# A change to a kernel

A Trainium2 kernel in Tile. Each change is traced through the code before it is run; then its result is given, and at the end why.

## The kernel

This version passes the check below.

~~~python
from contextlib import ExitStack
import numpy as np
import concourse.bacc as bacc
import concourse.bass as bass
import concourse.tile as tile
from concourse import mybir
from concourse._compat import with_exitstack
from concourse.bass_utils import run_bass_kernel_spmd
from concourse.masks import make_causal_mask, make_identity
FP = mybir.dt.float32
I32 = mybir.dt.int32
AF = mybir.ActivationFunctionType
ALU = mybir.AluOpType
AX = mybir.AxisListType
PSUM = bass.MemoryType.PSUM
P = 128
D = 256
KD = D // P
S = 512
NT = S // P
FF = 704
FH = FF // 2
NFC = (FF + P - 1) // P
HEADS = 16
HD = D // HEADS
HPT = P // HD
RANK = 16
SLOTS = 1024
NS = SLOTS // P
HID = 1024
NH = HID // P
DECAY = 0.99
LN_EPS = 1e-5
NORM_EPS = 1e-12
QBLK = 16
SHRINK = 1.0 - 2.0**-22
ROUND = 1.5 * 2.0**22
EXPONENT = 0x7F800000
STAGES = ("ffn", "retention", "ffn", "moe", "attention", "moe")
@with_exitstack
def macaron(ctx: ExitStack, tc: tile.TileContext, a: dict, out: bass.AP):
    nc = tc.nc
    B = out.shape[0]
    const = ctx.enter_context(tc.tile_pool(name="const", bufs=1))
    xres = ctx.enter_context(tc.tile_pool(name="xres", bufs=1))
    small = ctx.enter_context(tc.tile_pool(name="small", bufs=4))
    psum = ctx.enter_context(tc.tile_pool(name="psum", bufs=1, space=PSUM))
    def bank(name):
        return psum.tile([P, 512], FP, tag="one", name=name, bufs=4)
    def banks(name):
        return psum.tile([P, 2, 512], FP, tag="two", name=name, bufs=2)
    xs = []
    for b in range(B):
        xb = xres.tile([P, NT, D], FP, tag=f"x{b}", name=f"x{b}")
        xs.append(xb)
    def load_x(b):
        nc.sync.dma_start(out=xs[b], in_=a["L0_attn_x"][b].rearrange("(c p) d -> p c d", p=P))
    def weight(name, shape, src):
        t = const.tile(shape, FP, tag=name, name=name)
        nc.sync.dma_start(out=t, in_=src)
        return t
    def rows(src):
        return src.rearrange("(c p) d -> p c d", p=P)
    ident = const.tile([P, P], FP, tag="ident", name="ident")
    make_identity(nc, ident)
    causal = const.tile([P, P], FP, tag="causal", name="causal")
    make_causal_mask(nc, causal, mask_val=-1e30)
    neghalf = const.tile([P, NS], FP, tag="neghalf", name="neghalf")
    nc.gpsimd.memset(neghalf, -0.5)
    load_x(0)
    def power(src, n, name):
        r = small.tile([P, NS], FP, tag="power", name=name)
        nc.gpsimd.tensor_tensor(out=r[:, :n], in0=src, in1=neghalf[:, :n], op=ALU.pow)
        return r[:, :n]
    def moments(b, name):
        st = small.tile([P, NT, 6], FP, tag="st", name=f"st_{name}")
        mv = small.tile([P, NT, 2], FP, tag="mv", name=f"mv_{name}")
        for c in range(NT):
            nc.vector.bn_stats(out=st[:, c, :], in_=xs[b][:, c, :])
            nc.vector.bn_aggr(out=mv[:, c, :], in_=st[:, c, :])
        ve = small.tile([P, NT], FP, tag="ve", name=f"ve_{name}")
        nc.vector.tensor_scalar(ve, mv[:, :, 1], LN_EPS, None, ALU.add)
        return mv, power(ve, NT, f"rstd_{name}")
    def centred(dst, b, mv, scale):
        for c in range(NT):
            nc.vector.tensor_scalar(
                dst[:, c, :], xs[b][:, c, :], mv[:, c, 0:1], scale[:, c : c + 1], ALU.subtract, ALU.mult
            )
    def tokens_to_columns(dst, src, name, scale=None, copy=None):
        for d in range(KD):
            ps = bank(f"tr_{name}_{d}")
            for c in range(NT):
                nc.tensor.transpose(ps[:, c * P : (c + 1) * P], src[:, c, d * P : (d + 1) * P], ident)
            if scale is None:
                nc.scalar.copy(dst[:, d, :], ps)
            else:
                nc.vector.tensor_scalar(dst[:, d, :], ps, scale[:, d : d + 1], None, ALU.mult)
    def layernorm_columns(pool, b, name):
        mv, rstd = moments(b, name)
        y = pool.tile([P, NT, D], FP, tag="y", name=f"y_{name}")
        centred(y, b, mv, rstd)
        yT = pool.tile([P, KD, S], FP, tag="yT", name=f"yT_{name}")
        tokens_to_columns(yT, y, name)
        return yT
    def quantise(pool, v, name):
        w = v.shape[1]
        n = w // QBLK
        v3 = v.rearrange("p (n k) -> p n k", k=QBLK)
        amax = pool.tile([P, n], FP, tag=f"amax{n}", name=f"amax_{name}")
        nc.vector.tensor_reduce(amax, v3, AX.X, ALU.max, apply_absolute_value=True)
        scale = pool.tile([P, n], FP, tag=f"scale{n}", name=f"scale_{name}")
        nc.vector.tensor_scalar(scale, amax, 1.0 / 6.0, 1e-12, ALU.mult, ALU.max)
        rec = pool.tile([P, n], FP, tag=f"rec{n}", name=f"rec_{name}")
        nc.vector.reciprocal(rec, scale)
        nc.vector.tensor_scalar(rec, rec, SHRINK, None, ALU.mult)
        nc.vector.tensor_tensor(v3, v3, rec.unsqueeze(2).to_broadcast([P, n, QBLK]), ALU.mult)
        e = pool.tile([P, w], FP, tag=f"e{n}", name=f"e_{name}")
        nc.vector.tensor_scalar(e.bitcast(I32), v.bitcast(I32), EXPONENT, None, ALU.bitwise_and)
        nc.vector.tensor_scalar(e, e, 1.0, None, ALU.max)
        nc.vector.scalar_tensor_tensor(v, e, ROUND, v, ALU.mult, ALU.add)
        nc.vector.scalar_tensor_tensor(v, e, -ROUND, v, ALU.mult, ALU.add)
        nc.vector.tensor_tensor(v3, v3, scale.unsqueeze(2).to_broadcast([P, n, QBLK]), ALU.mult)
    w_in = const.tile([P, KD, 2 * FF], FP, tag="w_in", name="w_in")
    w_dn = const.tile([P, NFC, D], FP, tag="w_dn", name="w_dn")
    seT = const.tile([P, KD, SLOTS], FP, tag="seT", name="seT")
    lora = {}
    with tc.tile_pool(name="prep", bufs=1) as prep:
        nw = 2 * FF // P
        full, rest = FF // P, FF % P
        gu = prep.tile([P, nw, D], FP, tag="gu", name="gu")
        wg, wu = a["L0_ffn_w_gate"], a["L0_ffn_w_up"]
        nc.sync.dma_start(out=gu[:, :full, :], in_=rows(wg[: full * P]))
        nc.sync.dma_start(out=gu[:rest, full, :], in_=wg[full * P :])
        nc.sync.dma_start(out=gu[rest:, full, :], in_=wu[: P - rest])
        nc.sync.dma_start(out=gu[:, full + 1 :, :], in_=rows(wu[P - rest :]))
        dn = prep.tile([P, KD, FF], FP, tag="dn", name="dn")
        nc.sync.dma_start(out=dn, in_=rows(a["L0_ffn_w_down"]))
        for b in range(1, B):
            load_x(b)
        Wq = weight("Wq", [P, KD, D], rows(a["L0_attn_Wq"]))
        Wk = weight("Wk", [P, KD, D], rows(a["L0_attn_Wk"]))
        Wv = weight("Wv", [P, KD, D], rows(a["L0_attn_Wv"]))
        Wo = weight("Wo", [P, KD, D], rows(a["L0_attn_Wo"]))
        bq = weight("bq", [P, KD], a["L0_attn_bq"].rearrange("(c p) -> p c", p=P))
        bk = weight("bk", [P, KD], a["L0_attn_bk"].rearrange("(c p) -> p c", p=P))
        decT = weight("decT", [P, P], a["decay_T"])
        dec0 = weight("dec0", [P, P], a["decay_first"])
        decl = weight("decl", [P, 1], a["decay_last"])
        hmask = weight("hmask", [P, HPT], a["head_mask"])
        gx = weight("gx", [P, KD], a["L1_ffn_gamma_x"].rearrange("(c p) -> p c", p=P))
        gs = weight("gs", [P, KD], a["L1_ffn_gamma_slot"].rearrange("(c p) -> p c", p=P))
        w1 = weight("w1", [P, KD, HID], rows(a["L1_ffn_w1"]))
        w2 = weight("w2", [P, NH, D], rows(a["L1_ffn_w2"]))
        se = prep.tile([P, NS, D], FP, tag="se", name="se")
        nc.sync.dma_start(out=se, in_=a["L1_ffn_slot_embeds"].rearrange("c p d -> p c d"))
        quantise(prep, gu.rearrange("p c d -> p (c d)"), "gu")
        for c in range(nw):
            ps = bank(f"gut_{c}")
            for d in range(KD):
                nc.tensor.transpose(ps[:, d * P : (d + 1) * P], gu[:, c, d * P : (d + 1) * P], ident)
            nc.scalar.copy(
                w_in[:, :, c * P : (c + 1) * P], ps[:, : KD * P].rearrange("p (d n) -> p d n", d=KD)
            )
        quantise(prep, dn.rearrange("p c d -> p (c d)"), "dn")
        for c in range(NFC):
            k = min(P, FF - c * P)
            ps = bank(f"dnt_{c}")
            for d in range(KD):
                nc.tensor.transpose(ps[:k, d * P : (d + 1) * P], dn[:, d, c * P : c * P + k], ident)
            nc.scalar.copy(w_dn[:k, c, :], ps[:k, :D])
        for n in "qkvo":
            wT = prep.tile([P, KD, D], FP, tag="wT", name=f"wT_{n}", bufs=2)
            nc.sync.dma_start(out=wT, in_=rows(a[f"L1_attn_w{n}"]))
            la = prep.tile([RANK, D], FP, tag="la", name=f"la_{n}", bufs=2)
            nc.sync.dma_start(out=la, in_=a[f"L1_attn_a{n}"])
            lb = prep.tile([RANK, D], FP, tag="lb", name=f"lb_{n}", bufs=2)
            nc.sync.dma_start(out=lb, in_=a[f"L1_attn_b{n}"])
            eff = const.tile([P, KD, D], FP, tag=f"eff{n}", name=f"eff{n}")
            ps = bank(f"lora_{n}")
            for d in range(KD):
                nc.tensor.matmul(
                    ps[:, d * D : (d + 1) * D], la[:, d * P : (d + 1) * P], lb, start=True, stop=True
                )
            nc.vector.scalar_tensor_tensor(
                eff, ps.rearrange("p (c d) -> p c d", c=KD), 1.0 / RANK, wT, ALU.mult, ALU.add
            )
            lora[n] = eff
        ss = prep.tile([P, NS], FP, tag="ss", name="ss")
        sq = prep.tile([P, D], FP, tag="sq", name="sq")
        for c in range(NS):
            nc.scalar.activation(sq, se[:, c, :], AF.Square, accum_out=ss[:, c : c + 1])
        nc.vector.tensor_scalar(ss, ss, NORM_EPS**2, None, ALU.max)
        rn = power(ss, NS, "rn_se")
        for c in range(NS):
            nc.vector.tensor_scalar(
                se[:, c, :], se[:, c, :], rn[:, c : c + 1], float(D) ** 0.5, ALU.mult, ALU.mult
            )
        for h in range(NS // NT):
            tokens_to_columns(
                seT[:, :, h * S : (h + 1) * S], se[:, h * NT : (h + 1) * NT, :], f"se{h}", scale=gs
            )
    def ffn(tag):
        with tc.tile_pool(name=f"ffn{tag}", bufs=2) as pool:
            for b in range(B):
                nm = f"f{tag}_{b}"
                mv, rstd = moments(b, nm)
                y = pool.tile([P, NT, D], FP, tag="y", name=f"y_{nm}")
                centred(y, b, mv, rstd)
                quantise(pool, y.rearrange("p c d -> p (c d)"), f"x_{nm}")
                yT = pool.tile([P, KD, S], FP, tag="yT", name=f"yT_{nm}")
                tokens_to_columns(yT, y, nm)
                for g in range(NT // 2):
                    h = pool.tile([P, 2, FF], FP, tag="h", name=f"h_{nm}_{g}")
                    for c in range(2):
                        t = 2 * g + c
                        for f in range(2):
                            gate = bank(f"gate_{nm}_{t}_{f}")
                            up = bank(f"up_{nm}_{t}_{f}")
                            for ps, off in ((gate, 0), (up, FF)):
                                for d in range(KD):
                                    nc.tensor.matmul(
                                        ps[:, :FH],
                                        yT[:, d, t * P : (t + 1) * P],
                                        w_in[:, d, off + f * FH : off + (f + 1) * FH],
                                        start=(d == 0),
                                        stop=(d == KD - 1),
                                    )
                            sil = pool.tile([P, FH], FP, tag="sil", name=f"sil_{nm}_{t}_{f}")
                            nc.scalar.activation(sil, gate[:, :FH], AF.Silu)
                            nc.vector.tensor_tensor(h[:, c, f * FH : (f + 1) * FH], sil, up[:, :FH], ALU.mult)
                    quantise(pool, h.rearrange("p c f -> p (c f)"), f"h_{nm}_{g}")
                    hT = pool.tile([P, NFC, 2 * P], FP, tag="hT", name=f"hT_{nm}_{g}")
                    for f in range(NFC):
                        k = min(P, FF - f * P)
                        ps = bank(f"hTp_{nm}_{g}_{f}")
                        for c in range(2):
                            nc.tensor.transpose(ps[:k, c * P : (c + 1) * P], h[:, c, f * P : f * P + k], ident)
                        nc.scalar.copy(hT[:k, f, :], ps[:k, : 2 * P])
                    ps = bank(f"dn_{nm}_{g}")
                    for c in range(2):
                        for f in range(NFC):
                            k = min(P, FF - f * P)
                            nc.tensor.matmul(
                                ps[:, c * D : (c + 1) * D],
                                hT[:k, f, c * P : (c + 1) * P],
                                w_dn[:k, f, :],
                                start=(f == 0),
                                stop=(f == NFC - 1),
                            )
                    xv = xs[b][:, 2 * g : 2 * g + 2, :]
                    nc.vector.scalar_tensor_tensor(
                        xv, ps.rearrange("p (c d) -> p c d", c=2), 0.5, xv, ALU.mult, ALU.add
                    )
    def project(dst_bank, yT, w, o):
        for d in range(KD):
            nc.tensor.matmul(
                dst_bank, w[:, d, o * P : (o + 1) * P], yT[:, d, :], start=(d == 0), stop=(d == KD - 1)
            )
    def project_tokens(dst, yT, w, t):
        for d in range(KD):
            nc.tensor.matmul(
                dst, yT[:, d, t * P : (t + 1) * P], w[:, d, :], start=(d == 0), stop=(d == KD - 1)
            )
    def retention(tag):
        block_decay = DECAY**P
        with tc.tile_pool(name=f"ret{tag}", bufs=2) as pool:
            for b in range(B):
                nm = f"r{tag}_{b}"
                yT = layernorm_columns(pool, b, nm)
                qT = pool.tile([P, KD, S], FP, tag="qT", name=f"qT_{nm}")
                kT = pool.tile([P, KD, S], FP, tag="kT", name=f"kT_{nm}")
                for o in range(KD):
                    for dst, w, bias in ((qT, Wq, bq), (kT, Wk, bk)):
                        ps = bank(f"qk_{nm}_{o}")
                        project(ps, yT, w, o)
                        nc.scalar.activation(dst[:, o, :], ps, AF.Sigmoid, bias=bias[:, o : o + 1])
                v = pool.tile([P, NT, D], FP, tag="v", name=f"v_{nm}")
                vd = pool.tile([P, NT - 1, D], FP, tag="vd", name=f"vd_{nm}")
                for g in range(NT // 2):
                    ps = bank(f"v_{nm}_{g}")
                    for c in range(2):
                        project_tokens(ps[:, c * D : (c + 1) * D], yT, Wv, 2 * g + c)
                    nc.scalar.activation(
                        v[:, 2 * g : 2 * g + 2, :], ps.rearrange("p (c d) -> p c d", c=2), AF.Copy, scale=1.0 - DECAY
                    )
                nc.vector.tensor_scalar(vd, v[:, : NT - 1, :], decl, None, ALU.mult)
                qd = pool.tile([P, KD, NT - 1, P], FP, tag="qd", name=f"qd_{nm}")
                for o in range(KD):
                    nc.vector.tensor_tensor(
                        qd[:, o],
                        qT[:, o, P:].rearrange("p (n t) -> p n t", t=P),
                        dec0.unsqueeze(1).to_broadcast([P, NT - 1, P]),
                        ALU.mult,
                    )
                k = pool.tile([P, NT - 1, D], FP, tag="k", name=f"k_{nm}")
                for n in range(NT - 1):
                    ps = bank(f"k_{nm}_{n}")
                    for o in range(KD):
                        nc.tensor.transpose(ps[:, o * P : (o + 1) * P], kT[:, o, n * P : (n + 1) * P], ident)
                    nc.scalar.copy(k[:, n, :], ps[:, :D])
                ps = bank(f"a_{nm}")
                for n in range(NT):
                    sl = slice(n * P, (n + 1) * P)
                    for o in range(KD):
                        nc.tensor.matmul(ps[:, sl], kT[:, o, sl], qT[:, o, sl], start=(o == 0), stop=(o == KD - 1))
                aT = pool.tile([P, NT, P], FP, tag="aT", name=f"aT_{nm}")
                nc.vector.tensor_tensor(
                    aT,
                    ps.rearrange("p (n t) -> p n t", t=P),
                    decT.unsqueeze(1).to_broadcast([P, NT, P]),
                    ALU.mult,
                )
                kv = pool.tile([P, NT - 1, KD, D], FP, tag="kv", name=f"kv_{nm}")
                for n in range(NT - 1):
                    ps = bank(f"kv_{nm}_{n}")
                    for o in range(KD):
                        nc.tensor.matmul(
                            ps[:, o * D : (o + 1) * D], k[:, n, o * P : (o + 1) * P], vd[:, n, :], start=True, stop=True
                        )
                    ps3 = ps.rearrange("p (o d) -> p o d", o=KD)
                    if n == 0:
                        nc.vector.tensor_copy(kv[:, n], ps3)
                    else:
                        nc.vector.scalar_tensor_tensor(kv[:, n], kv[:, n - 1], block_decay, ps3, ALU.mult, ALU.add)
                ytT = pool.tile([P, KD, S], FP, tag="ytT", name=f"ytT_{nm}")
                for o in range(KD):
                    vs = slice(o * P, (o + 1) * P)
                    ps = bank(f"yt_{nm}_{o}")
                    for n in range(NT):
                        sl = slice(n * P, (n + 1) * P)
                        nc.tensor.matmul(ps[:, sl], v[:, n, vs], aT[:, n, :], start=True, stop=(n == 0))
                        if n > 0:
                            for d in range(KD):
                                nc.tensor.matmul(
                                    ps[:, sl], kv[:, n - 1, d, vs], qd[:, d, n - 1, :], start=False, stop=(d == KD - 1)
                                )
                    nc.scalar.copy(ytT[:, o, :], ps)
                for g in range(NT // 2):
                    ps = bank(f"o_{nm}_{g}")
                    for c in range(2):
                        project_tokens(ps[:, c * D : (c + 1) * D], ytT, Wo, 2 * g + c)
                    xv = xs[b][:, 2 * g : 2 * g + 2, :]
                    nc.vector.tensor_tensor(xv, xv, ps.rearrange("p (c d) -> p c d", c=2), ALU.add)
    def moe(tag):
        nh = SLOTS // S
        with tc.tile_pool(name=f"moe{tag}", bufs=2) as pool:
            for b in range(B):
                nm = f"m{tag}_{b}"
                mv, rstd = moments(b, nm)
                nsq = small.tile([P, NT], FP, tag="nsq", name=f"nsq_{nm}")
                nc.vector.tensor_tensor(nsq, rstd, rstd, ALU.mult)
                nc.vector.tensor_tensor(nsq, nsq, mv[:, :, 1], ALU.mult)
                nc.vector.tensor_scalar(nsq, nsq, float(D), NORM_EPS**2, ALU.mult, ALU.max)
                rn = power(nsq, NT, f"rn_{nm}")
                cs = small.tile([P, NT], FP, tag="cs", name=f"cs_{nm}")
                nc.vector.scalar_tensor_tensor(cs, rstd, float(D) ** 0.5, rn, ALU.mult, ALU.mult)
                y = pool.tile([P, NT, D], FP, tag="y", name=f"y_{nm}")
                centred(y, b, mv, cs)
                yT = pool.tile([P, KD, S], FP, tag="yT", name=f"yT_{nm}")
                tokens_to_columns(yT, y, nm, scale=gx)
                procs = []
                for half in range(nh):
                    dsp = pool.tile([P, NT, S], FP, tag="dsp", name=f"dsp_{nm}_{half}")
                    for jj in range(NT):
                        j = half * NT + jj
                        ps = bank(f"lt_{nm}_{j}")
                        for d in range(KD):
                            nc.tensor.matmul(
                                ps, seT[:, d, j * P : (j + 1) * P], yT[:, d, :], start=(d == 0), stop=(d == KD - 1)
                            )
                        nmax = small.tile([P, 1], FP, tag="nmax", name=f"nmaxt_{nm}_{j}")
                        nc.vector.tensor_reduce(nmax, ps, AX.X, ALU.max, negate=True)
                        ex = pool.tile([P, S], FP, tag="ex", name=f"ex_{nm}_{j}")
                        esum = small.tile([P, 1], FP, tag="esum", name=f"esumt_{nm}_{j}")
                        nc.scalar.activation(ex, ps, AF.Exp, bias=nmax, accum_out=esum)
                        rs = small.tile([P, 1], FP, tag="rs", name=f"rst_{nm}_{j}")
                        nc.vector.reciprocal(rs, esum)
                        nc.vector.tensor_scalar(ex, ex, rs, None, ALU.mult)
                        pt = bank(f"dt_{nm}_{j}")
                        for i in range(NT):
                            nc.tensor.transpose(pt[:, i * P : (i + 1) * P], ex[:, i * P : (i + 1) * P], ident)
                        nc.vector.tensor_copy(
                            dsp[:, :, jj * P : (jj + 1) * P], pt.rearrange("p (i n) -> p i n", i=NT)
                        )
                    slT = pool.tile([P, KD, S], FP, tag="slT", name=f"slT_{nm}_{half}")
                    for d in range(KD):
                        ps = bank(f"sl_{nm}_{half}_{d}")
                        for i in range(NT):
                            nc.tensor.matmul(
                                ps, y[:, i, d * P : (d + 1) * P], dsp[:, i, :], start=(i == 0), stop=(i == NT - 1)
                            )
                        nc.vector.tensor_scalar(slT[:, d, :], ps, gx[:, d : d + 1], None, ALU.mult)
                    hids = []
                    for n in range(NH):
                        ps = bank(f"h_{nm}_{half}_{n}")
                        project(ps, slT, w1, n)
                        hid = pool.tile([P, S], FP, tag="hid", name=f"hid_{nm}_{half}_{n}", bufs=12)
                        nc.scalar.activation(hid, ps, AF.Gelu)
                        hids.append(hid)
                    for jj in range(NT):
                        ps = bank(f"p_{nm}_{half}_{jj}")
                        for n in range(NH):
                            nc.tensor.matmul(
                                ps[:, :D],
                                hids[n][:, jj * P : (jj + 1) * P],
                                w2[:, n, :],
                                start=(n == 0),
                                stop=(n == NH - 1),
                            )
                        proc = pool.tile([P, D], FP, tag="proc", name=f"proc_{nm}_{half}_{jj}", bufs=12)
                        nc.scalar.copy(proc, ps[:, :D])
                        procs.append(proc)
                for i in range(NT):
                    ps = banks(f"l_{nm}_{i}")
                    for half in range(nh):
                        for d in range(KD):
                            nc.tensor.matmul(
                                ps[:, half, :],
                                yT[:, d, i * P : (i + 1) * P],
                                seT[:, d, half * S : (half + 1) * S],
                                start=(d == 0),
                                stop=(d == KD - 1),
                            )
                    nmax = small.tile([P, 1], FP, tag="nmax", name=f"nmax_{nm}_{i}")
                    nc.vector.tensor_reduce(nmax, ps, AX.XY, ALU.max, negate=True)
                    ex = pool.tile([P, nh, S], FP, tag="exc", name=f"exc_{nm}_{i}")
                    esum = small.tile([P, 1], FP, tag="esum", name=f"esum_{nm}_{i}")
                    nc.scalar.activation(ex, ps, AF.Exp, bias=nmax, accum_out=esum)
                    rs = small.tile([P, 1], FP, tag="rs", name=f"rs_{nm}_{i}")
                    nc.vector.reciprocal(rs, esum)
                    nc.vector.tensor_scalar(rs, rs, 0.5, None, ALU.mult)
                    pt = banks(f"ct_{nm}_{i}")
                    for j in range(NS):
                        sl = slice((j % NT) * P, (j % NT + 1) * P)
                        nc.tensor.transpose(pt[:, j // NT, sl], ex[:, j // NT, sl], ident)
                    cmb = pool.tile([P, nh, S], FP, tag="cmb", name=f"cmb_{nm}_{i}", bufs=4)
                    nc.vector.tensor_copy(cmb, pt)
                    po = bank(f"mo_{nm}_{i}")
                    for j in range(NS):
                        sl = slice((j % NT) * P, (j % NT + 1) * P)
                        nc.tensor.matmul(
                            po[:, :D], cmb[:, j // NT, sl], procs[j], start=(j == 0), stop=(j == NS - 1)
                        )
                    xv = xs[b][:, i, :]
                    nc.vector.scalar_tensor_tensor(xv, po[:, :D], rs, xv, ALU.mult, ALU.add)
    def attention(tag):
        with tc.tile_pool(name=f"att{tag}", bufs=2) as pool:
            for b in range(B):
                nm = f"a{tag}_{b}"
                yT = layernorm_columns(pool, b, nm)
                v = pool.tile([P, NT, D], FP, tag="v", name=f"v_{nm}")
                for g in range(NT // 2):
                    ps = bank(f"v_{nm}_{g}")
                    for c in range(2):
                        project_tokens(ps[:, c * D : (c + 1) * D], yT, lora["v"], 2 * g + c)
                    nc.scalar.copy(v[:, 2 * g : 2 * g + 2, :], ps.rearrange("p (c d) -> p c d", c=2))
                cx = pool.tile([P, NT, D], FP, tag="cx", name=f"cx_{nm}")
                for o in range(KD):
                    psq = bank(f"q_{nm}_{o}")
                    project(psq, yT, lora["q"], o)
                    qm = pool.tile([P, HPT, S], FP, tag="qm", name=f"qm_{nm}_{o}")
                    for h in range(HPT):
                        if h % 2:
                            nc.scalar.mul(qm[:, h, :], psq, hmask[:, h : h + 1])
                        else:
                            nc.vector.tensor_scalar(qm[:, h, :], psq, hmask[:, h : h + 1], None, ALU.mult)
                    psk = bank(f"k_{nm}_{o}")
                    project(psk, yT, lora["k"], o)
                    kT = pool.tile([P, S], FP, tag="kT", name=f"kT_{nm}_{o}")
                    nc.scalar.copy(kT, psk)
                    for i in range(NT):
                        w = (i + 1) * P
                        hb = S // w
                        esum = small.tile([P, HPT], FP, tag="esum8", name=f"esum_{nm}_{o}_{i}")
                        pc = bank(f"c_{nm}_{o}_{i}")
                        for g in range(HPT // (2 * hb)):
                            ng = f"{nm}_{o}_{i}_{g}"
                            h0 = g * 2 * hb
                            ps = banks(f"s_{ng}")
                            ps4 = ps[:, :, : hb * w].rearrange("p u (h w) -> p u h w", h=hb)
                            for h in range(2 * hb):
                                nc.tensor.matmul(
                                    ps4[:, h // hb, h % hb, :],
                                    qm[:, h0 + h, i * P : w],
                                    kT[:, :w],
                                    start=True,
                                    stop=True,
                                )
                            dg = ps4[:, :, :, i * P : w]
                            nc.vector.tensor_tensor(
                                dg,
                                dg,
                                causal.unsqueeze(1).unsqueeze(1).to_broadcast([P, 2, hb, P]),
                                ALU.add,
                            )
                            nmax = small.tile([P, 2, hb], FP, tag=f"nmax{hb}", name=f"nmax_{ng}")
                            nc.vector.tensor_reduce(nmax, ps4, AX.X, ALU.max, negate=True)
                            pr = pool.tile([P, 2 * hb, w], FP, tag="pr", name=f"pr_{ng}")
                            for h in range(2 * hb):
                                nc.scalar.activation(
                                    pr[:, h, :],
                                    ps4[:, h // hb, h % hb, :],
                                    AF.Exp,
                                    bias=nmax[:, h // hb, h % hb : h % hb + 1],
                                    accum_out=esum[:, h0 + h : h0 + h + 1],
                                )
                            blocks = [(h, j) for h in range(2 * hb) for j in range(i + 1)]
                            for at in range(0, len(blocks), 4):
                                some = blocks[at : at + 4]
                                pt = bank(f"pt_{ng}_{at}")
                                for m, (h, j) in enumerate(some):
                                    nc.tensor.transpose(
                                        pt[:, m * P : (m + 1) * P], pr[:, h, j * P : (j + 1) * P], ident
                                    )
                                pT = pool.tile([P, S], FP, tag="pT", name=f"pT_{ng}_{at}", bufs=3)
                                n = len(some) * P
                                if at % 8:
                                    nc.scalar.copy(pT[:, :n], pt[:, :n])
                                else:
                                    nc.vector.tensor_copy(pT[:, :n], pt[:, :n])
                                for m, (h, j) in enumerate(some):
                                    hh = h0 + h
                                    hd = slice((o * HPT + hh) * HD, (o * HPT + hh + 1) * HD)
                                    nc.tensor.matmul(
                                        pc[:, hh * HD : (hh + 1) * HD],
                                        pT[:, m * P : (m + 1) * P],
                                        v[:, j, hd],
                                        start=(j == 0),
                                        stop=(j == i),
                                    )
                        rs = small.tile([P, HPT], FP, tag="rs8", name=f"rs_{nm}_{o}_{i}")
                        nc.vector.reciprocal(rs, esum)
                        nc.vector.tensor_tensor(
                            cx[:, i, o * P : (o + 1) * P].rearrange("p (h d) -> p h d", d=HD),
                            pc[:, :P].rearrange("p (h d) -> p h d", d=HD),
                            rs.unsqueeze(2).to_broadcast([P, HPT, HD]),
                            ALU.mult,
                        )
                cxT = pool.tile([P, KD, S], FP, tag="cxT", name=f"cxT_{nm}")
                tokens_to_columns(cxT, cx, f"cx_{nm}")
                for g in range(NT // 2):
                    ps = bank(f"o_{nm}_{g}")
                    for c in range(2):
                        project_tokens(ps[:, c * D : (c + 1) * D], cxT, lora["o"], 2 * g + c)
                    xv = xs[b][:, 2 * g : 2 * g + 2, :]
                    nc.vector.tensor_tensor(xv, xv, ps.rearrange("p (c d) -> p c d", c=2), ALU.add)
    stages = {"ffn": ffn, "retention": retention, "moe": moe, "attention": attention}
    for n, name in enumerate(STAGES):
        stages[name](n)
    for b in range(B):
        nc.sync.dma_start(out=out[b].rearrange("(c p) d -> p c d", p=P), in_=xs[b])
_TRANSPOSED = [f"L1_attn_{m}{n}" for m in "wb" for n in "qkvo"]
def _constants():
    t = np.arange(P, dtype=np.float64)
    ahead = t[None, :] - t[:, None]
    own = np.arange(P)[:, None] // HD == np.arange(HPT)[None, :]
    return {
        "decay_T": np.where(ahead >= 0, DECAY ** np.maximum(ahead, 0), 0.0),
        "decay_first": np.broadcast_to(DECAY**t, (P, P)),
        "decay_last": (DECAY ** (P - 1 - t) * DECAY)[:, None],
        "head_mask": np.where(own, HD**-0.5, 0.0),
    }
def kernel(**inputs):
    nc = bacc.Bacc("TRN2", target_bir_lowering=False, num_devices=1)
    arrays = {}
    for name, v in inputs.items():
        v = np.asarray(v)
        arrays[name] = np.ascontiguousarray(v.T if name in _TRANSPOSED else v)
    for name, v in _constants().items():
        arrays[name] = np.ascontiguousarray(v, dtype=np.float32)
    args = {
        name: nc.dram_tensor(f"in_{name}", v.shape, mybir.dt.from_np(v.dtype), kind="ExternalInput").ap()
        for name, v in arrays.items()
    }
    out = nc.dram_tensor("out_0", inputs["L0_attn_x"].shape, FP, kind="ExternalOutput").ap()
    with tile.TileContext(nc) as tc:
        macaron(tc, args, out)
    r = run_bass_kernel_spmd(nc, [{f"in_{name}": v for name, v in arrays.items()}], core_ids=[0])
    return r.results[0]["out_0"]
~~~

## The check

Each version is built for the chip and then run in the instruction-level simulator with its race detector on. The run must end, and the outputs must be finite and agree with the reference within bounds. A version can fail by a data race, a semaphore race, a deadlock, NaN or inf, wrong values, a read of memory that it has not written, or a refusal by the build. The simulator fills memory that was never written with NaN and refuses most reads of bytes that still belong to an earlier tile. Tile gives a tile its slot at its first write; tiles of one tag take their slots in the order in which the code first writes them, while other ready work may be reordered; a deadlock over slots is found when the kernel is built.

## Change 1, to the kernel above

~~~diff
--- before.py
+++ after.py
@@ -123,6 +123,7 @@
     w_in = const.tile([P, KD, 2 * FF], FP, tag="w_in", name="w_in")
     w_dn = const.tile([P, NFC, D], FP, tag="w_dn", name="w_dn")
     seT = const.tile([P, KD, SLOTS], FP, tag="seT", name="seT")
+    w1g = const.tile([P, KD, HID], FP, tag="w1g", name="w1g")
     lora = {}
     with tc.tile_pool(name="prep", bufs=1) as prep:
         nw = 2 * FF // P
@@ -149,7 +150,8 @@
         hmask = weight("hmask", [P, HPT], a["head_mask"])
         gx = weight("gx", [P, KD], a["L1_ffn_gamma_x"].rearrange("(c p) -> p c", p=P))
         gs = weight("gs", [P, KD], a["L1_ffn_gamma_slot"].rearrange("(c p) -> p c", p=P))
-        w1 = weight("w1", [P, KD, HID], rows(a["L1_ffn_w1"]))
+        w1 = prep.tile([P, KD, HID], FP, tag="w1", name="w1")
+        nc.sync.dma_start(out=w1, in_=rows(a["L1_ffn_w1"]))
         w2 = weight("w2", [P, NH, D], rows(a["L1_ffn_w2"]))
         se = prep.tile([P, NS, D], FP, tag="se", name="se")
         nc.sync.dma_start(out=se, in_=a["L1_ffn_slot_embeds"].rearrange("c p d -> p c d"))
@@ -185,6 +187,10 @@
                 eff, ps.rearrange("p (c d) -> p c d", c=KD), 1.0 / RANK, wT, ALU.mult, ALU.add
             )
             lora[n] = eff
+        gxs = prep.tile([P, KD], FP, tag="gxs", name="gxs")
+        nc.vector.tensor_tensor(gxs, gx, gs, ALU.mult)
+        for d in range(KD):
+            nc.vector.tensor_scalar(w1g[:, d, :], w1[:, d, :], gx[:, d : d + 1], None, ALU.mult)
         ss = prep.tile([P, NS], FP, tag="ss", name="ss")
         sq = prep.tile([P, D], FP, tag="sq", name="sq")
         for c in range(NS):
@@ -197,7 +203,7 @@
             )
         for h in range(NS // NT):
             tokens_to_columns(
-                seT[:, :, h * S : (h + 1) * S], se[:, h * NT : (h + 1) * NT, :], f"se{h}", scale=gs
+                seT[:, :, h * S : (h + 1) * S], se[:, h * NT : (h + 1) * NT, :], f"se{h}", scale=gxs
             )
     def ffn(tag):
         with tc.tile_pool(name=f"ffn{tag}", bufs=2) as pool:
@@ -343,8 +349,14 @@
                     nc.vector.tensor_tensor(xv, xv, ps.rearrange("p (c d) -> p c d", c=2), ALU.add)
     def moe(tag):
         nh = SLOTS // S
+        W = D + 1
         with tc.tile_pool(name=f"moe{tag}", bufs=2) as pool:
-            for b in range(B):
+            def spread(ps, cols, n):
+                for c in range(n):
+                    nc.tensor.transpose(
+                        ps[:, c * P : (c + 1) * P], cols[:, c : c + 1].to_broadcast([P, P]), ident
+                    )
+            def weights(b):
                 nm = f"m{tag}_{b}"
                 mv, rstd = moments(b, nm)
                 nsq = small.tile([P, NT], FP, tag="nsq", name=f"nsq_{nm}")
@@ -354,95 +366,111 @@
                 rn = power(nsq, NT, f"rn_{nm}")
                 cs = small.tile([P, NT], FP, tag="cs", name=f"cs_{nm}")
                 nc.vector.scalar_tensor_tensor(cs, rstd, float(D) ** 0.5, rn, ALU.mult, ALU.mult)
-                y = pool.tile([P, NT, D], FP, tag="y", name=f"y_{nm}")
-                centred(y, b, mv, cs)
+                y = pool.tile([P, NT, W], FP, tag="y", name=f"y_{nm}")
+                nc.gpsimd.memset(y[:, :, D:], 1.0)
+                centred(y[:, :, :D], b, mv, cs)
                 yT = pool.tile([P, KD, S], FP, tag="yT", name=f"yT_{nm}")
-                tokens_to_columns(yT, y, nm, scale=gx)
-                procs = []
+                tokens_to_columns(yT, y, nm)
+                lg = pool.tile([P, NS, S], FP, tag="lg", name=f"lg_{nm}")
+                smax = small.tile([P, NS], FP, tag="smax", name=f"smax_{nm}")
+                for j in range(NS):
+                    ps = bank(f"lt_{nm}_{j}")
+                    for d in range(KD):
+                        nc.tensor.matmul(
+                            ps, seT[:, d, j * P : (j + 1) * P], yT[:, d, :], start=(d == 0), stop=(d == KD - 1)
+                        )
+                    nc.vector.tensor_scalar(
+                        lg[:, j, :], ps, 1.0, None, ALU.mult, ALU.max, accum_out=smax[:, j : j + 1]
+                    )
+                pm = banks(f"sm_{nm}")
+                for h in range(nh):
+                    spread(pm[:, h, :], smax[:, h * NT : (h + 1) * NT], NT)
+                sm = pool.tile([P, nh, S], FP, tag="sm", name=f"sm_{nm}", bufs=1)
+                nc.scalar.copy(sm, pm)
+                ed = pool.tile([P, NT, nh, S], FP, tag="ed", name=f"ed_{nm}", bufs=1)
+                nmax = small.tile([P, NT], FP, tag="nmaxt", name=f"nmaxt_{nm}")
+                for i in range(NT):
+                    pl = banks(f"l_{nm}_{i}")
+                    for j in range(NS):
+                        nc.tensor.transpose(
+                            pl[:, j // NT, (j % NT) * P : (j % NT + 1) * P], lg[:, j, i * P : (i + 1) * P], ident
+                        )
+                    nc.vector.tensor_tensor(ed[:, i], pl, sm, ALU.subtract)
+                    nc.vector.tensor_reduce(nmax[:, i : i + 1], pl, AX.XY, ALU.max, negate=True)
+                    nc.scalar.activation(ed[:, i], ed[:, i], AF.Exp)
+                pn = bank(f"nm_{nm}")
+                spread(pn, nmax, NT)
+                for j in range(NS):
+                    nc.vector.tensor_tensor(lg[:, j, :], lg[:, j, :], pn, ALU.add)
+                    if j % NT == NT - 1:
+                        nc.scalar.activation(lg[:, j - NT + 1 : j + 1, :], lg[:, j - NT + 1 : j + 1, :], AF.Exp)
+                return y, ed, lg
+            def experts(b, y, ed, ec):
+                nm = f"m{tag}_{b}"
+                proc = pool.tile([P, NS, W], FP, tag="proc", name=f"proc_{nm}")
+                nc.gpsimd.memset(proc[:, :, D:], 2.0)
                 for half in range(nh):
-                    dsp = pool.tile([P, NT, S], FP, tag="dsp", name=f"dsp_{nm}_{half}")
+                    slT = pool.tile([P, KD, S], FP, tag="slT", name=f"slT_{nm}_{half}")
+                    pT = banks(f"slT_{nm}_{half}")
                     for jj in range(NT):
                         j = half * NT + jj
-                        ps = bank(f"lt_{nm}_{j}")
-                        for d in range(KD):
-                            nc.tensor.matmul(
-                                ps, seT[:, d, j * P : (j + 1) * P], yT[:, d, :], start=(d == 0), stop=(d == KD - 1)
-                            )
-                        nmax = small.tile([P, 1], FP, tag="nmax", name=f"nmaxt_{nm}_{j}")
-                        nc.vector.tensor_reduce(nmax, ps, AX.X, ALU.max, negate=True)
-                        ex = pool.tile([P, S], FP, tag="ex", name=f"ex_{nm}_{j}")
-                        esum = small.tile([P, 1], FP, tag="esum", name=f"esumt_{nm}_{j}")
-                        nc.scalar.activation(ex, ps, AF.Exp, bias=nmax, accum_out=esum)
-                        rs = small.tile([P, 1], FP, tag="rs", name=f"rst_{nm}_{j}")
-                        nc.vector.reciprocal(rs, esum)
-                        nc.vector.tensor_scalar(ex, ex, rs, None, ALU.mult)
-                        pt = bank(f"dt_{nm}_{j}")
-                        for i in range(NT):
-                            nc.tensor.transpose(pt[:, i * P : (i + 1) * P], ex[:, i * P : (i + 1) * P], ident)
-                        nc.vector.tensor_copy(
-                            dsp[:, :, jj * P : (jj + 1) * P], pt.rearrange("p (i n) -> p i n", i=NT)
-                        )
-                    slT = pool.tile([P, KD, S], FP, tag="slT", name=f"slT_{nm}_{half}")
-                    for d in range(KD):
-                        ps = bank(f"sl_{nm}_{half}_{d}")
+                        ps = bank(f"sl_{nm}_{j}")
                         for i in range(NT):
                             nc.tensor.matmul(
-                                ps, y[:, i, d * P : (d + 1) * P], dsp[:, i, :], start=(i == 0), stop=(i == NT - 1)
+                                ps[:, :W],
+                                ed[:, i, half, jj * P : (jj + 1) * P],
+                                y[:, i, :],
+                                start=(i == 0),
+                                stop=(i == NT - 1),
                             )
-                        nc.vector.tensor_scalar(slT[:, d, :], ps, gx[:, d : d + 1], None, ALU.mult)
+                        rs = small.tile([P, 1], FP, tag="rs", name=f"rst_{nm}_{j}")
+                        nc.vector.reciprocal(rs, ps[:, D:W])
+                        sl = pool.tile([P, D], FP, tag="sl", name=f"sl_{nm}_{j}")
+                        nc.vector.tensor_scalar(sl, ps[:, :D], rs, None, ALU.mult)
+                        for d in range(KD):
+                            nc.tensor.transpose(pT[:, d, jj * P : (jj + 1) * P], sl[:, d * P : (d + 1) * P], ident)
+                    nc.scalar.copy(slT, pT)
                     hids = []
                     for n in range(NH):
                         ps = bank(f"h_{nm}_{half}_{n}")
-                        project(ps, slT, w1, n)
-                        hid = pool.tile([P, S], FP, tag="hid", name=f"hid_{nm}_{half}_{n}", bufs=12)
+                        project(ps, slT, w1g, n)
+                        hid = pool.tile([P, S], FP, tag="hid", name=f"hid_{nm}_{half}_{n}", bufs=10)
                         nc.scalar.activation(hid, ps, AF.Gelu)
                         hids.append(hid)
-                    for jj in range(NT):
-                        ps = bank(f"p_{nm}_{half}_{jj}")
-                        for n in range(NH):
-                            nc.tensor.matmul(
-                                ps[:, :D],
-                                hids[n][:, jj * P : (jj + 1) * P],
-                                w2[:, n, :],
-                                start=(n == 0),
-                                stop=(n == NH - 1),
-                            )
-                        proc = pool.tile([P, D], FP, tag="proc", name=f"proc_{nm}_{half}_{jj}", bufs=12)
-                        nc.scalar.copy(proc, ps[:, :D])
-                        procs.append(proc)
+                    for g in range(NT // 2):
+                        ps = bank(f"p_{nm}_{half}_{g}")
+                        for c in range(2):
+                            jj = 2 * g + c
+                            for n in range(NH):
+                                nc.tensor.matmul(
+                                    ps[:, c * D : (c + 1) * D],
+                                    hids[n][:, jj * P : (jj + 1) * P],
+                                    w2[:, n, :],
+                                    start=(n == 0),
+                                    stop=(n == NH - 1),
+                                )
+                        j = half * NT + 2 * g
+                        nc.scalar.copy(proc[:, j : j + 2, :D], ps.rearrange("p (c d) -> p c d", c=2))
                 for i in range(NT):
-                    ps = banks(f"l_{nm}_{i}")
-                    for half in range(nh):
-                        for d in range(KD):
-                            nc.tensor.matmul(
-                                ps[:, half, :],
-                                yT[:, d, i * P : (i + 1) * P],
-                                seT[:, d, half * S : (half + 1) * S],
-                                start=(d == 0),
-                                stop=(d == KD - 1),
-                            )
-                    nmax = small.tile([P, 1], FP, tag="nmax", name=f"nmax_{nm}_{i}")
-                    nc.vector.tensor_reduce(nmax, ps, AX.XY, ALU.max, negate=True)
-                    ex = pool.tile([P, nh, S], FP, tag="exc", name=f"exc_{nm}_{i}")
-                    esum = small.tile([P, 1], FP, tag="esum", name=f"esum_{nm}_{i}")
-                    nc.scalar.activation(ex, ps, AF.Exp, bias=nmax, accum_out=esum)
-                    rs = small.tile([P, 1], FP, tag="rs", name=f"rs_{nm}_{i}")
-                    nc.vector.reciprocal(rs, esum)
-                    nc.vector.tensor_scalar(rs, rs, 0.5, None, ALU.mult)
-                    pt = banks(f"ct_{nm}_{i}")
-                    for j in range(NS):
-                        sl = slice((j % NT) * P, (j % NT + 1) * P)
-                        nc.tensor.transpose(pt[:, j // NT, sl], ex[:, j // NT, sl], ident)
-                    cmb = pool.tile([P, nh, S], FP, tag="cmb", name=f"cmb_{nm}_{i}", bufs=4)
-                    nc.vector.tensor_copy(cmb, pt)
                     po = bank(f"mo_{nm}_{i}")
                     for j in range(NS):
-                        sl = slice((j % NT) * P, (j % NT + 1) * P)
                         nc.tensor.matmul(
-                            po[:, :D], cmb[:, j // NT, sl], procs[j], start=(j == 0), stop=(j == NS - 1)
+                            po[:, :W],
+                            ec[:, j, i * P : (i + 1) * P],
+                            proc[:, j, :],
+                            start=(j == 0),
+                            stop=(j == NS - 1),
                         )
+                    rs = small.tile([P, 1], FP, tag="rs", name=f"rs_{nm}_{i}")
+                    nc.vector.reciprocal(rs, po[:, D:W])
                     xv = xs[b][:, i, :]
                     nc.vector.scalar_tensor_tensor(xv, po[:, :D], rs, xv, ALU.mult, ALU.add)
+            ready = weights(0)
+            for b in range(B):
+                now = ready
+                if b + 1 < B:
+                    ready = weights(b + 1)
+                experts(b, *now)
     def attention(tag):
         with tc.tile_pool(name=f"att{tag}", bufs=2) as pool:
             for b in range(B):
~~~

### Trace

1. Hunks in order.
 - `w1g` [128,2,1024] joins `const`, 8192 B per partition. `w1` moves from `const` to `prep`.
 - `gxs = gx*gs` and `w1g = w1*gx` are computed on VectorE. seT is scaled by `gxs` instead of `gs`.
 - `moe` is split into `spread`, `weights(b)` and `experts(b, y, ed, ec)`. Tags: `y` (width 257), `yT`, `lg`, `sm` (bufs=1), `ed` (bufs=1), `proc`, `slT`, `sl`, `hid` (bufs=10). PSUM: tag `one` (4 slots) and tag `two` (2 slots).
 - The driver calls `weights(0)`, then per b `weights(b+1)` followed by `experts(b)`.

2. Prep. `w1` is written by its DMA and `gx`, `gs` by `weight(...)`, all before the `w1g` and `gxs` instructions. Both outputs are full: d runs 0 and 1 over all 1024 columns. `w1` is last read inside the `prep` block. Is any later read of the old name left? `project(ps, slT, w1g, n)` is the only use, so the move leaves nothing stale.

3. Arithmetic of the folded gamma. Logits were sum((se·gs)(y·gx)); now they are sum((se·gs·gx)·y), the same. Slots lose gx in `slT`, and `w1g` restores it on the contraction rows. The two agree apart from rounding.

4. `spread`. The input is `cols[:, c:c+1].to_broadcast([P, P])`, so in[p,q] = cols[p]; its transpose gives out[q,p] = cols[p]. Row q of `pm` therefore holds the slot maxima along the free axis, and row q of `pn` the negated token maxima. `ed[token, slot] = exp(l - smax)` and `lg[slot, token] = exp(l + nmax)` are the two softmax numerators.

5. Denominators. `y[:, :, D:]` is memset to 1.0, so column 256 of `ps[:, :W]` is the sum over tokens. `proc[:, :, D:]` is 2.0, so column 256 of `po` is twice the sum over slots, and its reciprocal carries the former 0.5. Each output of 257 fp32 is 1028 B, inside one bank. Both memsets target SBUF, which GpSimd may write.

6. Accumulator form. `tensor_scalar(lg, ps, 1.0, None, ALU.mult, ALU.max, accum_out=...)` has one PSUM input and an SBUF output. That op1 names the accumulator's reduction is how the line is meant; the Trainium skill does not state the builder's convention. `nc.vector.tensor_tensor(ed[:, i], pl, sm, ALU.subtract)` has one PSUM input and `sm` in SBUF, within the limit of one PSUM tensor input. The `lg + pn` add is likewise one SBUF and one PSUM input.

7. Space for the moe pool. y 4112×2, yT 4096×2, lg 16384×2, sm 4096, ed 16384, proc 8224×2, slT 4096×2, sl 1024×2, hid 2048×10: 116832 B before padding. The old pool summed to 106496 B, so growth is about 10 KB. B is not printed as a number, so the whole total cannot be formed.

8. Names. `slT_{nm}_{half}` is given to an SBUF tile and to a PSUM tile. Do equal names clash? `bank(f"qk_{nm}_{o}")` already issues one name twice per o in a version that builds, so a repeated name is not in itself refused.

9. Slot life of `ed`, one buffer. The code order of first writes is ed(0) in `weights(0)`, then ed(1) in `weights(1)`, and only afterwards come ed(0)'s readers in `experts(0)`: `ed[:, i, half, jj * P : (jj + 1) * P]`, through half 1, jj 3. So ed(1)'s first write, the subtract for i = 0, cannot get a slot until all eight slot-block products of batch 0 are done. Can `experts(0)` run ahead of it? That turns on the other tags.

10. Tag `two`, two slots, by hand. `weights(1)` writes pm(1), copied to `sm`; `sm` has one slot, but sm(0)'s readers are the subtracts in `weights(0)`, so it frees. Then pl_0(1) and pl_1(1) take the two slots. Each is read by the subtract into `ed[:, i]`, which waits on ed(0), so both stay held. pl_2(1) and pl_3(1) have no slot.

11. Tag `one`. Order of first writes: lt_0..lt_7 of batch 1, then `pn = bank(f"nm_{nm}")`, then sl_0 of `experts(0)`. pn(1) is written from `nmax`, whose columns 2 and 3 need pl_2(1) and pl_3(1). So pn(1) cannot be first written, and sl_0 of batch 0, later in the same tag, comes behind it.
 The cycle: ed(1) waits for the release of ed(0); that waits for the sl products of batch 0; sl_0 waits its turn behind pn(1); pn(1) waits for pl_2(1); pl_2(1) waits for pl_0(1)'s release; that waits for the subtract into ed(1).

12. Does it hold without the `one` link? pT of batch 0 is in tag `two`, after pl_3(1). Without pT the transposes of sl_0 and sl_1 cannot run, the two `sl` slots stay held, sl_2 stalls, and the half 1 products, also readers of ed(0), are out of reach with four banks. A second cycle closes the same way.

13. Does it need B above 1? `if b + 1 < B` calls `weights(1)` only with two or more batches. B's value is not printed, but the loops `range(1, B)` and `tag=f"x{b}"` are written for several. For the other two-slot tags, y(2), lg(2) and yT(2) come after `experts(0)` and reuse slots whose readers precede them; only `ed` is one deep across the overlap.

14. Weighing. Values, operands and initialisation appear sound. The prefetch of `weights(b + 1)` ahead of `experts(b)` with `ed` at bufs=1 makes a slot cycle on every schedule once there are two batches, and the slot pass at build meets it before any simulation. Remaining doubt is B equal to 1, or a total over SBUF. The forecast is a deadlock found at build.

Verdict before the run: it deadlocks (chance of passing: 6 in 100).

### Result

The version deadlocked.

~~~text
DeadlockException: Deadlock detected!
Tile y_m3_2_5716 (needed by I-5717, InstMemset from kernel.py::370) is waiting for a slot of tag 'y' of pool 'moe3' (bufs=2); all of that tag's slots are held by y_m3_0_5118, y_m3_1_5269.
Tile proc_m3_2_6292 (needed by I-6293, InstMemset from kernel.py::411) is waiting for a slot of tag 'proc' of pool 'moe3' (bufs=2); all of that tag's slots are held by proc_m3_0_5398, proc_m3_1_5845.
Tile mv_m3_6_7483 (needed by I-7485, InstBNStatsAggregate from kernel.py::80) is waiting for a slot of tag 'mv' of pool 'small' (bufs=4); all of that tag's slots are held by mv_m3_2_5695, mv_m3_3_6142, mv_m3_4_6589, mv_m3_5_7036.
Tile ed_m3_1_5333 (needed by I-5344, InstTensorTensor from kernel.py::398) is waiting for a slot of tag 'ed' of pool 'moe3' (bufs=1); all of that tag's slots are held by ed_m3_0_5182.
Tile l_m3_1_2_5359 (needed by I-5360, InstMatmult from kernel.py::395) is waiting for a slot of tag 'two' of pool 'psum' (bufs=2); all of that tag's slots are held by l_m3_1_0_5335, l_m3_1_1_5347.
If the tiles on a line above must be live at the same time, raise bufs= for their tag or give some of them another tag.
  line 604, in kernel: with tile.TileContext(nc) as tc:
~~~

## Trying a fix

Steps 9 to 11 found it: ed_m3_1_5333 lacks a slot because ed_m3_0_5182 holds the only one (bufs=1), and l_m3_1_2_5359 waits behind l_m3_1_0_5335 and l_m3_1_1_5347. The prefetch needs two ed slots; other tags must yield 16384 B.

~~~diff
--- before.py
+++ after.py
@@ -370,5 +370,5 @@
                 nc.gpsimd.memset(y[:, :, D:], 1.0)
                 centred(y[:, :, :D], b, mv, cs)
-                yT = pool.tile([P, KD, S], FP, tag="yT", name=f"yT_{nm}")
+                yT = pool.tile([P, KD, S], FP, tag="yT", name=f"yT_{nm}", bufs=1)
                 tokens_to_columns(yT, y, nm)
                 lg = pool.tile([P, NS, S], FP, tag="lg", name=f"lg_{nm}")
@@ -388,5 +388,5 @@
                 sm = pool.tile([P, nh, S], FP, tag="sm", name=f"sm_{nm}", bufs=1)
                 nc.scalar.copy(sm, pm)
-                ed = pool.tile([P, NT, nh, S], FP, tag="ed", name=f"ed_{nm}", bufs=1)
+                ed = pool.tile([P, NT, nh, S], FP, tag="ed", name=f"ed_{nm}", bufs=2)
                 nmax = small.tile([P, NT], FP, tag="nmaxt", name=f"nmaxt_{nm}")
                 for i in range(NT):
@@ -408,8 +408,8 @@
             def experts(b, y, ed, ec):
                 nm = f"m{tag}_{b}"
-                proc = pool.tile([P, NS, W], FP, tag="proc", name=f"proc_{nm}")
+                proc = pool.tile([P, NS, W], FP, tag="proc", name=f"proc_{nm}", bufs=1)
                 nc.gpsimd.memset(proc[:, :, D:], 2.0)
                 for half in range(nh):
-                    slT = pool.tile([P, KD, S], FP, tag="slT", name=f"slT_{nm}_{half}")
+                    slT = pool.tile([P, KD, S], FP, tag="slT", name=f"slT_{nm}_{half}", bufs=1)
                     pT = banks(f"slT_{nm}_{half}")
                     for jj in range(NT):
@@ -435,5 +435,5 @@
                         ps = bank(f"h_{nm}_{half}_{n}")
                         project(ps, slT, w1g, n)
-                        hid = pool.tile([P, S], FP, tag="hid", name=f"hid_{nm}_{half}_{n}", bufs=10)
+                        hid = pool.tile([P, S], FP, tag="hid", name=f"hid_{nm}_{half}_{n}", bufs=8)
                         nc.scalar.activation(hid, ps, AF.Gelu)
                         hids.append(hid)
~~~

Across `weights(b + 1)` only y, ed and lg stay live, each now two deep; yT, proc and slT finish before reuse, and one half needs eight hid tiles. Ed adds 16384 B; the others return 4096 + 8224 + 4096 + 4096 = 20512 B. With B likely 8, the total is about 208200 B against about 212,800. Remaining risk: the untested `accum_out` form and the broadcast transposes, values the deadlock hid. Chance of passing: 83 in 100.

The patched version passed the check.

The run confirms that the patched version builds and passes; it was not run on a chip. It cures the fault and keeps the prefetch, giving up second buffers of `yT`, `proc` and `slT` and two `hid` slots. "needs two ed slots" is too strong: `experts` drawing PSUM slots ahead of the next `weights` would also break the cycle. "must yield 16384 B" ignores spare room; no run tested the second `ed` buffer without the trims.

## Why change 1 failed

The deciding rule is stated with the check: tiles of one tag are first written in code order, so a later tile waits its turn even when its own inputs are ready. Before the change each batch finished its writes and reads in the code before the next batch began. A tile waiting for a slot held by an earlier batch therefore depended only on earlier code, and no cycle across batches could close.

On a chip. The build stops while the instructions are being ordered, so no program exists and nothing reaches a chip.

The trace in hindsight. The forecast of a deadlock at build was right. Steps 9, 10 and 12 decided it: `ed` one deep, both `two` slots held, and `pT` of batch 0 behind `pl_3(1)`. The message confirms the first two links by name and leaves the third to the ordering rule.

Step 11 overstates one link: the first transpose into `pn` reads only column 0 of `nmax`, so the wait for columns 2 and 3 does not show that `pn(1)` cannot be first written. The cycle of step 12 does not need that link.

Step 12 gives its reason thinly: the half 1 products are out of reach because the `h_` banks come earlier in tag `one` and need `slT`, itself waiting for `pT`.

Step 13's doubt over B is settled, since `mv_m3_6_7483` shows at least seven batches. Step 6 guessed the `accum_out` convention; the patched version leaves that line as it was and passes. Step 7 left the space total open. The patched version fits, but it changes the buffer counts of the moe pool, so its pass does not show whether the failing version's total fitted.

To carry over. When a change issues the next batch's producer before the current batch's consumer, check for a tag with fewer slots than it has tiles live across the overlap. Then check whether any tile that the consumer must write before it frees such a slot stands, in a shared tag, behind a producer tile that waits for that slot, directly or through other tiles.
